# A change to a kernel

A Trainium2 kernel in raw Bass. Each change is traced through the code before it is run; then its result is given, and at the end why.

## The inputs

From the reference program:

~~~python
kernel_name = 'mk_adj_preln_d1_adj_r2_0b76ef'
_drawn_inputs = setup_inputs
def setup_inputs(seed: int=0):
    np.random.seed(seed)
    _w = jnp.asarray
    def _rec_inputs():
        import jax
        import jax.numpy as jnp
        _gk = jax.random.key(seed)
        x = -0.0005207 + 1.001 * jax.random.normal(jax.random.fold_in(_gk, 1), (4096, 128), jnp.float32)
        _w = (1.0 + jnp.arange(4096, dtype=jnp.float32)) ** (-0.5)
        _w = _w / _w.mean()
        _pij = jnp.clip(0.00195312 * _w[:, None] * _w[None, :], 0.0, 1.0)
        _a = jax.random.uniform(jax.random.fold_in(_gk, 2), (4096, 4096)) < _pij
        adj = _a.astype(jnp.int32)
        return (x, adj)
    x, adj = _rec_inputs()
    def _L0_gnn_setup():
        import jax, jax.numpy as jnp
        import numpy as np
        N, IN_DIM, OUT_DIM = (4096, 128, 128)
        NEG_INF = -1000000000.0
        key = jax.random.key(seed)
        k1, k2, k3, k4 = jax.random.split(key, 4)
        X = jax.random.normal(k1, (N, IN_DIM), dtype=jnp.float32)
        A = jax.random.randint(k2, (N, N), 0, 2).astype(jnp.int32)
        W_fc = jax.random.normal(k3, (IN_DIM, OUT_DIM), dtype=jnp.float32) * (1.0 / np.sqrt(IN_DIM))
        b_fc = jnp.zeros((OUT_DIM,), dtype=jnp.float32)
        w_att = jax.random.normal(k4, (2 * OUT_DIM,), dtype=jnp.float32) * (1.0 / np.sqrt(2 * OUT_DIM))
        b_att = jnp.zeros((), dtype=jnp.float32)
        return {'X': X, 'A': A, 'W_fc': W_fc, 'b_fc': b_fc, 'w_att': w_att, 'b_att': b_att}
    _L0_gnn_all = _L0_gnn_setup()
    _L0_gnn_in = {k: v for k, v in _L0_gnn_all.items() if k in ('W_fc', 'b_fc', 'w_att', 'b_att')}
    del _L0_gnn_all
    return {'x': x, 'adj': adj, 'L0_gnn_W_fc': _L0_gnn_in['W_fc'], 'L0_gnn_b_fc': _L0_gnn_in['b_fc'], 'L0_gnn_w_att': _L0_gnn_in['w_att'], 'L0_gnn_b_att': _L0_gnn_in['b_att']}
def setup_inputs(seed=0):
    import zlib
    import numpy as np
    out = dict(_drawn_inputs(seed))
    spreads = {'L0_gnn_b_fc': (0.0, 0.1)}
    factors = {}
    for name, (base, spread) in spreads.items():
        noise = np.random.default_rng([zlib.crc32(name.encode()), seed]).standard_normal(out[name].shape)
        drawn = base * np.exp(spread * noise) if base else spread * noise
        out[name] = jnp.asarray(drawn.astype(out[name].dtype))
    for name, factor in factors.items():
        out[name] = (out[name] * factor).astype(out[name].dtype)
    return out
~~~

## The kernel

This version passes the check below. Parts that the changes do not touch are left out, as marked.

~~~python
from contextlib import ExitStack
import concourse.bass as bass
from concourse import mybir
P = 128
BLOCK = 512
ALU = mybir.AluOpType
ACT = mybir.ActivationFunctionType
BF16 = mybir.dt.bfloat16
F32 = mybir.dt.float32
F32R = mybir.dt.float32r
I32 = mybir.dt.int32
AX_X = mybir.AxisListType.X
RMAX = bass.bass_isa.ReduceOp.max
NEG_INF = -1.0e9
EPS = 1.0e-5
SHIFT = 40.0
LEAST = 2.0 ** -80
MAX_SPREAD = 60.0
LOWEST_SCORE = -9.0e8
HALF_NORM = 5.7
HIGH_BITS = -4096
STEEP = 1000.0
WIDE_ROWS = 16
GROUPS = [(0, 16), (16, 6), (22, 6), (28, 4)]
BANKS = [None, [6, 0, 1, 2, 3, 4], [6, 0, 1, 2, 3, 4], [6, 0, 1, 2]]
RING = 4
MASKS = 6
STEPS = [1, 2, 2, 4]
STAGES = [(0, 4), (4, 8), (8, 16), (16, 32)]
SPANS = [(0, 8), (8, 16), (16, 32)]
def units_of(tiles):
    out = []
    for g, step in enumerate(STEPS):
        out += [(g, t, step) for t in range(0, tiles, step)]
    return out
def gnn_kernel(nc, x, adj_0, adj_1, adj_2, adj_3, adj, w_fc, w_fc_t_and_a, b_a_b_att, out):
    N, D = x.shape
    T = N // P
    PER = BLOCK // P
    CHUNKS = T // PER
    STAGE_OF = [next(k for k, (t0, t1) in enumerate(STAGES) if t0 <= t < t1) for t in range(T)]
    adj_g = [adj_0, adj_1, adj_2, adj_3]
    UNITS = units_of(T)
    FIRST = [min(n for n, u in enumerate(UNITS) if u[0] == g) for g in range(len(GROUPS))]
    COUNT = [sum(u[0] == g for u in UNITS) for g in range(len(GROUPS))]
    LAST = len(UNITS) - 1
    LAST_PAIR = LAST // 2
    LAST_GROUP = len(GROUPS) - 1
    BLOCKS = WIDE_ROWS // PER
    SINGLES = list(range(FIRST[LAST_GROUP] // 2 - 1, LAST_PAIR))
    LAST_ROW, LAST_TILES = GROUPS[LAST_GROUP]
    COLS_OF_LAST = STEPS[LAST_GROUP] * LAST_TILES * P
    PARTS = 4
    PART = COLS_OF_LAST // PARTS
    HALVED = [FIRST[LAST_GROUP], FIRST[LAST_GROUP] + 1]
    PIECES = [4, GROUPS[1][1] - 4, 4, GROUPS[2][1] - 4]
    LATE_STORES = [(16, 20, 1), (20, 24, 3), (24, LAST_ROW, 4)]
    STORES = BLOCKS + len(LATE_STORES) + LAST_TILES
    SPLITS = [(0, 1), (1, 2), (2, 4)] + [(t, t + PER) for t in range(PER, T, PER)]
    assert D == P and all(c % 4 == 0 for c in COUNT)
    def split_of(t):
        return next(i for i, (t0, t1) in enumerate(SPLITS) if t0 <= t < t1)
    COLS = [step * GROUPS[g][1] * P for g, _, step in UNITS]
    WIDE = 2 * (D + 1)
    SHARED = [n for n, u in enumerate(UNITS) if 20 <= n < LAST and n - FIRST[u[0]] >= (4 if u[0] < 3 else 1)]
    def share_of(n):
        return BLOCK if n in SHARED else 0
    def shared_before(n):
        return sum(m < n for m in SHARED)
    def local_of(n):
        return n - FIRST[UNITS[n][0]]
    def closes(n):
        g = UNITS[n][0]
        return 0 < g < LAST_GROUP and local_of(n) >= COUNT[g] - (1 if n // 2 in SINGLES else 2)
    def rows_before(g):
        return GROUPS[g][0] - WIDE_ROWS
    with ExitStack() as ctx:
        def sb(name, shape, dt):
            return ctx.enter_context(nc.sbuf_tensor(name, shape, dt))
        def sem(name):
            return ctx.enter_context(nc.semaphore(name))
        ring = sb("ring", [P, RING, 8 * BLOCK], I32)
        mask = sb("mask", [P, MASKS, 4 * BLOCK], F32R)
        mask_16 = mask[:].rearrange("p m n -> p (m n)").bitcast(BF16).rearrange("p (m n two) -> p m n two", m=MASKS, two=2)
        x_sb = sb("x_sb", [P, T, D], F32)
        relu = sb("relu", [P, T, D], F32)
        features = sb("features", [P, T, 2, D + 1], F32R)
# ... lines 88 to 150 left out
        d_scratch = nc.dram_tensor("d_scratch", [P, T], F32)
        bank = ctx.enter_context(nc.psum_tensor("bank", [P, 8, BLOCK], F32))
        DEN_BANK, OUT_BANK, SMALL_BANK = 4, 5, 7
# ... lines 154 to 158 left out
        ps_gen = bank[:, 3, 0:D]
        w_T_and_a_landed = sem("w_T_and_a_landed")
        w_landed = sem("w_landed")
        line_landed = sem("line_landed")
        x_landed = [sem(f"x_landed{k}") for k in range(len(STAGES))]
        first_landed = [sem(f"first_landed{i}") for i in range(2)]
        pair_landed = [sem(f"pair_landed{c}") for c in range(RING)]
        next_to_last_landed = sem("next_to_last_landed")
        last_landed = [sem(f"last_landed{i}") for i in range(PARTS)]
        cleared = sem("cleared")
        half_steep_ready = sem("half_steep_ready")
        ones_ready = sem("ones_ready")
        pick_set = sem("pick_set")
        constants_ready = sem("constants_ready")
        a_wide_ready = sem("a_wide_ready")
        v_in_psum = sem("v_in_psum")
        vector_chain = sem("vector_chain")
        pool_chain = sem("pool_chain")
        means_ready = sem("means_ready")
        late_means_ready = sem("late_means_ready")
        squares_ready = sem("squares_ready")
        relu_ready = sem("relu_ready")
        v_rows_ready = sem("v_rows_ready")
        lines_in_psum = sem("lines_in_psum")
        lines_ready = sem("lines_ready")
        d_ready = sem("d_ready")
        w_ready = sem("w_ready")
        w_over_std_ready = sem("w_over_std_ready")
        w_cols_ready = sem("w_cols_ready")
        weighted_ready = sem("weighted_ready")
        high_bits_ready = sem("high_bits_ready")
        high_ready = sem("high_ready")
        low_ready = sem("low_ready")
        masks_ready = sem("masks_ready")
        half_masks_ready = sem("half_masks_ready")
        shares_ready = sem("shares_ready")
        last_masks_ready = sem("last_masks_ready")
        sums_done = sem("sums_done")
        sums_copied = sem("sums_copied")
        fours_done = sem("fours_done")
        units_done = sem("units_done")
        row_sums_done = sem("row_sums_done")
        row_sums_copied = sem("row_sums_copied")
        w_parts_ready = sem("w_parts_ready")
        parts_added = sem("parts_added")
        turned = sem("turned")
        turned_ready = sem("turned_ready")
        row_products_done = sem("row_products_done")
        row_products_read = sem("row_products_read")
        bias_added = sem("bias_added")
        den_rows_ready = sem("den_rows_ready")
        den_in_psum = sem("den_in_psum")
        den_read = sem("den_read")
        products_done = sem("products_done")
        results_ready = sem("results_ready")
        last_results_ready = sem("last_results_ready")
        row_sum_ready = sem("row_sum_ready")
        mean_in_psum = sem("mean_in_psum")
        least_mean_ready = sem("least_mean_ready")
        single_landed = [sem(f"single_landed{i}") for i in range(len(SINGLES))]
        low_copied = sem("low_copied")
        last_parts_added = sem("last_parts_added")
        neg_min_ready = sem("neg_min_ready")
        neg_min_all_ready = sem("neg_min_all_ready")
        path_chosen = sem("path_chosen")
        out_stored = sem("out_stored")
        gen_d_ready = sem("gen_d_ready")
        gen_d_stored = sem("gen_d_stored")
        gen_d_landed = sem("gen_d_landed")
        gen_rows_landed = sem("gen_rows_landed")
        gen_tile_free = sem("gen_tile_free")
        gen_setup = sem("gen_setup")
        gen_relu_ready = sem("gen_relu_ready")
        gen_chain = sem("gen_chain")
        gen_scores_ready = sem("gen_scores_ready")
        gen_probs_ready = sem("gen_probs_ready")
        gen_transposed = sem("gen_transposed")
        gen_probs_T_ready = sem("gen_probs_T_ready")
        gen_products = sem("gen_products")
        gen_sums_T_ready = sem("gen_sums_T_ready")
        gen_out_in_psum = sem("gen_out_in_psum")
        gen_result_ready = sem("gen_result_ready")
        gen_out_stored = sem("gen_out_stored")
        x_v = x.rearrange("(p t) d -> p t d", p=P)
        out_v = out.rearrange("(p t) d -> p t d", p=P)
        adj_v = adj.rearrange("(p t) j -> p t j", p=P)
        def unit_landed(engine, n):
            pair = n // 2
            if pair == 0:
                engine.wait_ge(first_landed[n], 16)
            elif n == LAST - 1:
                engine.wait_ge(next_to_last_landed, 16)
            elif pair in SINGLES and n % 2 == 0:
                engine.wait_ge(single_landed[SINGLES.index(pair)], 16)
            else:
                engine.wait_ge(pair_landed[pair % RING], 16 * (pair // RING + (pair % RING > 0)))
        def mask_free(engine, n):
            before = n - MASKS
            if before < 0:
                return
            if UNITS[before][0] == 0:
                engine.wait_ge(fours_done, before // 4 + 1)
            elif closes(before):
                engine.wait_ge(row_sums_done, rows_before(UNITS[before][0] + 1))
            else:
                engine.wait_ge(units_done, sum(UNITS[m][0] > 0 and not closes(m) for m in range(before + 1)))
        block = ctx.enter_context(nc.Block())
        @block.sync
        def _(sp):
            def slot_free(pair):
                after = 2 * (pair - RING) + 2
                sp.wait_ge(masks_ready, after)
                if shared_before(after) > 0:
                    sp.wait_ge(shares_ready, shared_before(after))
            def load_x(k):
                tiles = slice(*STAGES[k])
                sp.dma_start(x_sb[:, tiles, :], x_v[:, tiles, :]).then_inc(x_landed[k], 16)
            load_x(0)
            load_x(1)
            for i in range(2):
                half = slice(i * 4 * BLOCK, (i + 1) * 4 * BLOCK)
                sp.dma_start(ring[:, 0, half], adj_g[0][0][:, half]).then_inc(first_landed[i], 16)
            load_x(2)
            for pair in range(1, LAST_PAIR):
                g, t0, step = UNITS[2 * pair]
                cols = 2 * COLS[2 * pair]
                if pair >= RING:
                    slot_free(pair)
                if pair in SINGLES:
                    half = cols // 2
                    sp.dma_start(ring[:, pair % RING, 0:half], adj_g[g][t0 // (2 * step)][:, 0:half]).then_inc(single_landed[SINGLES.index(pair)], 16)
                    sp.dma_start(ring[:, pair % RING, half:cols],
                                 adj_g[g][t0 // (2 * step)][:, half:cols]).then_inc(pair_landed[pair % RING], 16)
                else:
                    sp.dma_start(ring[:, pair % RING, 0:cols], adj_g[g][t0 // (2 * step)]).then_inc(pair_landed[pair % RING], 16)
                if pair == 2:
                    load_x(3)
            slot_free(LAST_PAIR)
            last_pair = adj_g[LAST_GROUP][COUNT[LAST_GROUP] // 2 - 1]
            sp.dma_start(ring[:, LAST_PAIR % RING, 0:COLS[LAST]], last_pair[:, 0:COLS[LAST]]).then_inc(next_to_last_landed, 16)
            for i in range(PARTS):
                cols = slice(COLS[LAST] + i * PART, COLS[LAST] + (i + 1) * PART)
                sp.dma_start(ring[:, LAST_PAIR % RING, cols], last_pair[:, cols]).then_inc(last_landed[i], 16)
            for k in range(BLOCKS):
                sp.wait_ge(results_ready, k + 1)
                rows = slice(k * PER, (k + 1) * PER)
                sp.dma_start(out_v[:, rows, :], x_sb[:, rows, :]).then_inc(out_stored, 16)
            for t0, t1, pieces in LATE_STORES:
                sp.wait_ge(row_products_read, pieces)
                sp.dma_start(out_v[:, t0:t1, :], x_sb[:, t0:t1, :]).then_inc(out_stored, 16)
            for m in range(1, LAST_TILES, 2):
                row = LAST_ROW + m
                sp.wait_ge(last_results_ready, m + 1)
                sp.dma_start(out_v[:, row, :], x_sb[:, row, :]).then_inc(out_stored, 16)
            sp.wait_ge(path_chosen, 1)
            general = sp.value_load(flag[0:1, 0:1], min_val=0, max_val=1)
            with sp.If(general != 0):
                sp.wait_ge(gen_d_ready, 1)
                sp.dma_start(d_scratch.ap(), d_logit[:]).then_inc(gen_d_stored, 16)
                sp.wait_ge(gen_d_stored, 16)
                sp.dma_start(gen_d, d_scratch.ap().rearrange("p t -> (p t)").partition_broadcast(P)).then_inc(gen_d_landed, 16)
                sp.wait_ge(out_stored, 16 * STORES)
                with sp.Fori(0, T) as s:
                    sp.wait_ge(gen_tile_free, s + 1)
                    sp.dma_start(gen_adj, adj_v[:, bass.ds(s, 1), :].rearrange("p o j -> p (o j)")).then_inc(gen_rows_landed, 16)
                    sp.dma_start(gen_x[:], x_v[:, bass.ds(s, 1), :].rearrange("p o d -> p (o d)")).then_inc(gen_rows_landed, 16)
                    sp.wait_ge(gen_result_ready, s + 1)
                    sp.dma_start(out_v[:, bass.ds(s, 1), :].rearrange("p o d -> p (o d)"), gen_x[:]).then_inc(gen_out_stored, 16)
                    sp.wait_ge(gen_out_stored, s * 16 + 16)
                    sp.sem_inc(gen_tile_free, 1)
            sp.end_ifs()
        @block.gpsimd
        def _(pool):
            nc.gpsimd.memset(ones_row[:], 1.0).then_inc(ones_ready, 1)
            nc.gpsimd.memset(half_steep[:], -0.5 * STEEP).then_inc(half_steep_ready, 1)
            nc.gpsimd.memset(ident[:], 0.0).then_inc(cleared, 1)
            nc.gpsimd.memset(pick[:], 0.0).then_inc(cleared, 1)
            nc.gpsimd.memset(w_cols[:].rearrange("p t c -> p (t c)").bitcast(F32), 0.0).then_inc(cleared, 1)
            pool.wait_ge(w_T_and_a_landed, 16)
            nc.gpsimd.tensor_copy(a_wide[:], a_cols.unsqueeze(2).to_broadcast([P, 2, P])).then_inc(a_wide_ready, 1)
            pool.wait_ge(a_wide_ready, 1)
            pool.wait_ge(cleared, 3)
            for q in range(4):
                nc.gpsimd.memset(pick[32 * q:32 * q + 32, q:q + 1], 1.0).then_inc(pick_set, 1)
            pool.wait_ge(pick_set, 4)
            nc.gpsimd.affine_select(out=ident[:], in_=ident[:], compare_op=ALU.not_equal, fill=1.0, base=0,
                                    pattern=[[-1, P]], channel_multiplier=1).then_inc(constants_ready, 1)
            for k, (t0, t1) in enumerate(STAGES):
                tiles = slice(t0, t1)
                pool.wait_ge(w_ready, k + 1)
                nc.gpsimd.tensor_copy(w_cols[:, tiles, 0], w_j[:, tiles]).then_inc(pool_chain, 1)
                pool.wait_ge(pool_chain, 3 * k + 1)
                nc.gpsimd.tensor_tensor(w_rest[:, tiles], w_j[:, tiles], w_cols[:, tiles, 0], ALU.subtract).then_inc(pool_chain, 1)
                pool.wait_ge(pool_chain, 3 * k + 2)
                nc.gpsimd.tensor_copy(w_cols[:, tiles, 1], w_rest[:, tiles]).then_inc(pool_chain, 1)
                pool.wait_ge(pool_chain, 3 * k + 3)
                nc.gpsimd.tensor_tensor(w_cols[:, tiles, 2], w_rest[:, tiles], w_cols[:, tiles, 1], ALU.subtract).then_inc(w_cols_ready, 1)
            pool.wait_ge(neg_min_ready, 1)
            nc.gpsimd.partition_all_reduce(neg_min_all[:], neg_min[:], P, RMAX).then_inc(neg_min_all_ready, 1)
        @block.scalar
        def _(act):
            act.dma_start(w_T_and_a[:], w_fc_t_and_a).then_inc(w_T_and_a_landed, 16)
            act.dma_start(line[:], b_a_b_att.unsqueeze(0)).then_inc(line_landed, 16)
            act.dma_start(w_sb[:], w_fc).then_inc(w_landed, 16)
            def weigh(u):
                t0, t1 = SPLITS[u]
                if u >= 2:
                    act.wait_ge(low_ready, u - 1)
                for t in range(t0, t1):
                    at = slice((t - t0) * D, (t - t0 + 1) * D)
                    last = nc.scalar.activation(weighted[:, u % 2, at], relu[:, t, :], ACT.Copy, scale=w_over_std[:, t:t + 1])
                last.then_inc(weighted_ready, 1)
            def take_high(u):
                t0, t1 = SPLITS[u]
                act.wait_ge(high_bits_ready, u + 1)
                nc.scalar.copy(features[:, t0:t1, 0, 0:D],
                               high_bits[:, u % 2, 0:(t1 - t0) * D].bitcast(F32).rearrange("p (t d) -> p t d", d=D)).then_inc(high_ready, 1)
            def relu_tiles(t0, t1):
                for t in range(t0, t1):
                    nc.scalar.activation(relu[:, t, :], x_sb[:, t, :], ACT.Relu, bias=neg_mean[:, t:t + 1]).then_inc(relu_ready, 1)
            LATE = SPANS[1][0]
            def late_means(t0, t1):
                if t0 in (SPANS[1][0], SPANS[2][0]):
                    act.wait_ge(x_landed[STAGE_OF[t0]], 16)
                for t in range(t0, t1):
                    nc.scalar.activation(features[:, t, 1, 0:D], x_sb[:, t, :], ACT.Copy, scale=-1.0 / D,
                                         accum_out=neg_mean[:, t:t + 1]).then_inc(late_means_ready, 1)
            def late_squares(t0, t1):
                for t in range(t0, t1):
                    act.wait_ge(late_means_ready, t - LATE + 1)
                    nc.scalar.activation(features[:, t, 0, 0:D], x_sb[:, t, :], ACT.Square, bias=neg_mean[:, t:t + 1],
                                         accum_out=var[:, t:t + 1]).then_inc(squares_ready, 1)
            def row_weights_of(k):
                tiles = slice(*STAGES[k])
                act.wait_ge(d_ready, k + 1)
                nc.scalar.activation(w_j[:, tiles], d_raw[:, tiles], ACT.Exp, bias=shift_minus_bound[:]).then_inc(w_ready, 1)
# ... lines 395 to 436 left out
            def share(n):
                begin, cols = n % 2 * COLS[n], COLS[n]
                part = share_of(n)
                unit_landed(act, n)
                mask_free(act, n)
                nc.scalar.activation(mask[:, n % MASKS, cols - part:cols], ring[:, n // 2 % RING, begin + cols - part:begin + cols],
                                     ACT.Sigmoid, bias=half_steep[:], scale=STEEP).then_inc(shares_ready, 1)
            def copy_row_sums(g):
                if g == 1:
                    act.wait_ge(products_done, BLOCKS)
                else:
                    act.wait_ge(turned, 2 * (g - 1))
                for b in range(GROUPS[g][1]):
                    act.wait_ge(row_sums_done, rows_before(g) + b + 1)
                    nc.scalar.copy(sums[:, b, :], bank[:, BANKS[g][b], 0:WIDE]).then_inc(row_sums_copied, 1)
            def copy_turned(k):
                tiles = PIECES[k]
                act.wait_ge(turned, k + 1)
                if k == 0:
                    act.wait_ge(den_in_psum, 1)
                else:
                    act.wait_ge(row_products_done, k)
                nc.scalar.activation(turned_sums[:, 0:tiles * P], bank[:, OUT_BANK, 0:tiles * P], ACT.Identity,
                                     bias=least_mean[:]).then_inc(turned_ready, 1)
            act.wait_ge(half_steep_ready, 1)
            for n in SHARED:
                g, local = UNITS[n][0], local_of(n)
                if g > 0 and n == SHARED[shared_before(FIRST[g])]:
                    if g == 1:
                        act.wait_ge(mean_in_psum, 1)
                        nc.scalar.activation(least_mean[:], ps_mean[:, 0:1], ACT.Copy, scale=LEAST).then_inc(least_mean_ready, 1)
                        act.wait_ge(least_mean_ready, 1)
                        for b in range(BLOCKS):
                            act.wait_ge(sums_done, b + 1)
                            nc.scalar.activation(sums_T[:, b, :], bank[:, b, :], ACT.Identity, bias=least_mean[:]).then_inc(sums_copied, 1)
                        act.wait_ge(fours_done, COUNT[0] // 4)
                        nc.scalar.copy(den_rows[:], bank[:, DEN_BANK, :]).then_inc(den_rows_ready, 1)
                    else:
                        copy_row_sums(g - 1)
                share(n)
                if (g, local) in ((2, 7), (3, 3)):
                    copy_turned(2 * (g - 2))
                if (g, local) in ((2, 11), (3, 5)):
                    copy_turned(2 * (g - 2) + 1)
            act.wait_ge(turned, 4)
            for b in range(LAST_TILES):
                act.wait_ge(row_sums_done, rows_before(LAST_GROUP) + b + 1)
                nc.scalar.copy(sums[:, b, D:WIDE], bank[:, BANKS[LAST_GROUP][b], D:WIDE]).then_inc(low_copied, 1)
            for m in range(LAST_TILES):
                act.wait_ge(turned, 4 + m + 1)
                nc.scalar.activation(sums[:, m, 0:D], bank[:, BANKS[LAST_GROUP][m], 0:P], ACT.Identity,
                                     bias=least_mean[:]).then_inc(turned_ready, 1)
            for m in range(0, LAST_TILES, 2):
                row = LAST_ROW + m
                act.wait_ge(last_results_ready, m + 1)
                act.dma_start(out_v[:, row, :], x_sb[:, row, :]).then_inc(out_stored, 16)
            act.wait_ge(path_chosen, 1)
            general = act.value_load(flag[0:1, 0:1], min_val=0, max_val=1)
            with act.If(general != 0):
                with act.Fori(0, T) as s:
                    act.wait_ge(gen_scores_ready, s + 1)
                    nc.scalar.activation(gen_prob, gen_score, ACT.Exp, bias=gen_neg_max[:],
                                         accum_out=gen_sum[:]).then_inc(gen_probs_ready, 1)
                    for k in range(CHUNKS):
                        act.wait_ge(gen_transposed, s * CHUNKS + k + 1)
                        if k >= 2:
                            act.wait_ge(gen_products, s * CHUNKS + k - 1)
                        nc.scalar.copy(weighted[:, k % 2, :], ps_transposed[k % 2]).then_inc(gen_probs_T_ready, 1)
                    act.wait_ge(gen_products, s * CHUNKS + CHUNKS)
                    nc.scalar.copy(gen_sums_T, ps_gen_sums).then_inc(gen_sums_T_ready, 1)
            act.end_ifs()
            act.wait_ge(out_stored, 16 * STORES)
        @block.vector
        def _(dve):
            chain = [0]
            def link(ins):
                chain[0] += 1
                ins.then_inc(vector_chain, 1)
                dve.wait_ge(vector_chain, chain[0])
            def mask_unit(n):
                begin = n % 2 * COLS[n]
                cols = COLS[n] - share_of(n)
                unit_landed(dve, n)
                mask_free(dve, n)
                half = 0
                if n in HALVED:
                    half = 2 * LAST_TILES * P
                    nc.vector.tensor_scalar(mask[:, n % MASKS, 0:half], ring[:, n // 2 % RING, begin:begin + half], 0.0, None,
                                            ALU.is_gt).then_inc(half_masks_ready, 1)
                nc.vector.tensor_scalar(mask[:, n % MASKS, half:cols], ring[:, n // 2 % RING, begin + half:begin + cols], 0.0, None,
                                        ALU.is_gt).then_inc(masks_ready, 1)
            def mask_quarter(n, i):
                if i == 0:
                    unit_landed(dve, n)
                    mask_free(dve, n)
                cols = slice(i * BLOCK, (i + 1) * BLOCK)
                last = nc.vector.tensor_scalar(mask[:, n % MASKS, cols], ring[:, n // 2 % RING, (n % 2 * 4 + i) * BLOCK:(n % 2 * 4 + i + 1) * BLOCK],
                                               0.0, None, ALU.is_gt)
                if i == 3:
                    last.then_inc(masks_ready, 1)
            def stats_of(t):
                if t == STAGES[1][0]:
                    dve.wait_ge(x_landed[1], 16)
                return nc.vector.bn_stats(stats[:, t, :], x_sb[:, t, :])
            def dot_of(t):
                if t == 0:
                    dve.wait_ge(v_rows_ready, 1)
                dve.wait_ge(relu_ready, t + 1)
                return nc.vector.scalar_tensor_tensor(out=features[:, t, 1, 0:D], in0=relu[:, t, :], scalar=1.0, in1=v_rows[:, 1, :],
                                                      op0=ALU.mult, op1=ALU.mult, accum_out=d_dot[:, t:t + 1])
            def sum_of_halves():
                tiles = slice(*SPANS[0])
                return nc.vector.tensor_tensor(neg_mean[:, tiles], stats[:, tiles, 4], stats[:, tiles, 1], ALU.add)
            def negative_mean():
                tiles = slice(*SPANS[0])
                return nc.vector.tensor_scalar(neg_mean[:, tiles], neg_mean[:, tiles], -0.5, None, ALU.mult)
            def deviations(k, between):
                tiles = slice(*SPANS[k])
                def step(ins, i):
                    chain[0] += 1
                    ins.then_inc(vector_chain, 1)
                    between(i)
                    dve.wait_ge(vector_chain, chain[0])
                if k == 0:
                    nc.vector.tensor_tensor(mean_diff[:, tiles], stats[:, tiles, 4], stats[:, tiles, 1], ALU.subtract)
                    link(nc.vector.tensor_tensor(var[:, tiles], stats[:, tiles, 2], stats[:, tiles, 5], ALU.add))
                    nc.vector.scalar_tensor_tensor(out=mean_diff[:, tiles], in0=mean_diff[:, tiles], scalar=0.25, in1=mean_diff[:, tiles],
                                                   op0=ALU.mult, op1=ALU.mult)
                    link(nc.vector.tensor_scalar(var[:, tiles], var[:, tiles], 1.0 / D, EPS, ALU.mult, ALU.add))
                    step(nc.vector.tensor_tensor(var[:, tiles], var[:, tiles], mean_diff[:, tiles], ALU.add), 0)
                else:
                    dve.wait_ge(squares_ready, tiles.stop - SPANS[1][0])
                    step(nc.vector.tensor_scalar(var[:, tiles], var[:, tiles], 1.0 / D, EPS, ALU.mult, ALU.add), 0)
                nc.vector.tensor_scalar(minus_half_var[:, tiles], var[:, tiles], -0.5, None, ALU.mult)
                step(nc.vector.tensor_scalar(seed[:, tiles], var[:, tiles].bitcast(I32), 1, None, ALU.logical_shift_right), 1)
                step(nc.vector.tensor_scalar(rstd[:, tiles].bitcast(I32), seed[:, tiles], -1.0, float(0x5F3759DF), ALU.mult, ALU.add), 2)
                for i in range(3, 12, 3):
                    step(nc.vector.tensor_tensor(newton[:, tiles], rstd[:, tiles], rstd[:, tiles], ALU.mult), i)
# ... lines 575 to 577 left out
            def between_0(i):
                if i == 5:
                    dve.wait_ge(v_rows_ready, 1)
                    nc.vector.scalar_tensor_tensor(out=product, in0=v_rows[:, 1, :], scalar=0.0, in1=v_rows[:, 1, :],
                                                   op0=ALU.max, op1=ALU.mult, accum_out=dst_square[:])
                elif 6 <= i < 10:
                    dot_of(i - 6)
                elif i == 10:
                    mask_quarter(0, 0)
            def between_1(i):
                if i < 8:
                    dot_of(8 + i)
            def between_2(i):
                if i < 4:
                    dot_of(16 + i)
                elif i < 8:
                    mask_quarter(12, i - 4)
                else:
                    dot_of(12 + i)
            def scores(k, last_dot=None):
                tiles = slice(*STAGES[k])
                if last_dot is not None:
                    link(last_dot)
                nc.vector.tensor_tensor(d_raw[:, tiles], d_dot[:, tiles], rstd[:, tiles], ALU.mult).then_inc(d_ready, 1)
            def row_weights(k):
                tiles = slice(*STAGES[k])
                dve.wait_ge(w_ready, k + 1)
                nc.vector.tensor_tensor(w_over_std[:, tiles], w_j[:, tiles], rstd[:, tiles], ALU.mult).then_inc(w_over_std_ready, 1)
            def split(u):
                t0, t1 = SPLITS[u]
                cols = (t1 - t0) * D
                dve.wait_ge(weighted_ready, u + 1)
                if u >= 2:
                    dve.wait_ge(high_ready, u - 1)
                nc.vector.tensor_scalar(high_bits[:, u % 2, 0:cols], weighted[:, u % 2, 0:cols].bitcast(I32), HIGH_BITS, None,
                                        ALU.bitwise_and).then_inc(high_bits_ready, 1)
                dve.wait_ge(high_bits_ready, u + 1)
                nc.vector.tensor_tensor(features[:, t0:t1, 1, 0:D], weighted[:, u % 2, 0:cols].rearrange("p (t d) -> p t d", d=D),
                                        high_bits[:, u % 2, 0:cols].bitcast(F32).rearrange("p (t d) -> p t d", d=D),
                                        ALU.subtract).then_inc(low_ready, 1)
            def inverse_of(g):
                r0, width = GROUPS[g]
                rows = slice(r0, r0 + width)
                if g == 0:
# ... lines 622 to 625 left out
                    dve.wait_ge(den_read, 1)
                else:
                    if g < LAST_GROUP:
                        dve.wait_ge(row_sums_copied, rows_before(g + 1))
# ... lines 630 to 632 left out
            def add_parts(g, tiles):
                dve.wait_ge(row_sums_copied, rows_before(g) + tiles[-1] + 1)
                for b in tiles:
                    last = nc.vector.tensor_tensor(sums[:, b, 0:D], sums[:, b, 0:D], sums[:, b, D + 1:WIDE - 1], ALU.add)
                if tiles[-1] in (3, GROUPS[g][1] - 1):
                    last.then_inc(parts_added, 1)
            def products_into(rows, in_bank):
                dve.wait_ge(bias_added, rows[-1] // PER + 1)
                for m, row in enumerate(rows):
                    last = nc.vector.scalar_tensor_tensor(out=x_sb[:, row, :], in0=bank[:, in_bank, m * D:(m + 1) * D],
                                                          scalar=inv_den[:, row:row + 1], in1=x_sb[:, row, :],
                                                          op0=ALU.mult, op1=ALU.add)
                return last
            def block_result(k):
                rows = range(k * PER, (k + 1) * PER)
                dve.wait_ge(products_done, k + 1)
                products_into(rows, (OUT_BANK, SMALL_BANK)[k % 2]).then_inc(results_ready, 1)
            def piece_result(k):
                r0 = GROUPS[1 + k // 2][0] + (4 if k % 2 else 0)
                rows = range(r0, r0 + PIECES[k])
                dve.wait_ge(row_products_done, k + 1)
                products_into(rows, SMALL_BANK).then_inc(row_products_read, 1)
# ... lines 655 to 705 left out
            for n in range(20, LAST):
# ... lines 707 to 721 left out
                for c in {32: [0], 33: [1], 34: [2], 35: [3], 52: [4], 53: [5], 54: [6], 55: [7]}.get(n, []):
                    rows = x_sb[:, c * PER:(c + 1) * PER, :]
                    nc.vector.tensor_tensor(rows, rows, b_row.unsqueeze(1).to_broadcast([P, PER, D]), ALU.add).then_inc(bias_added, 1)
                if n == 22:
# ... lines 726 to 728 left out
                if n in range(22, 22 + CHUNKS):
                    for i in range(PER):
                        t = (n - 22) * PER + i
                        if n == 22:
                            last = nc.vector.tensor_scalar(row_sum[:, i, :], relu[:, t, :], rstd[:, t:t + 1], None, ALU.mult)
                        else:
                            last = nc.vector.scalar_tensor_tensor(out=row_sum[:, i, :], in0=relu[:, t, :], scalar=rstd[:, t:t + 1],
                                                                  in1=row_sum[:, i, :], op0=ALU.mult, op1=ALU.add)
# ... lines 737 to 793 left out
            for m in range(LAST_TILES):
                row = LAST_ROW + m
                dve.wait_ge(row_products_done, 4 + m + 1)
                nc.vector.scalar_tensor_tensor(out=x_sb[:, row, :], in0=bank[:, BANKS[LAST_GROUP][m], 0:D], scalar=inv_den[:, row:row + 1],
                                               in1=x_sb[:, row, :], op0=ALU.mult, op1=ALU.add).then_inc(last_results_ready, 1)
            dve.wait_ge(path_chosen, 1)
            general = dve.value_load(flag[0:1, 0:1], min_val=0, max_val=1)
# ... lines 801 to 839 left out
        def _(pe):
# ... lines 841 to 847 left out
            def masks_of(n):
                if n < LAST:
                    pe.wait_ge(masks_ready, n + 1)
                if n in SHARED:
                    pe.wait_ge(shares_ready, shared_before(n + 1))
# ... lines 853 to 867 left out
            def bank_free(g, b):
                of = BANKS[g][b]
                if g > 1:
                    pe.wait_ge(row_sums_copied, rows_before(g - 1) + BANKS[g - 1].index(of) + 1)
                elif of < BLOCKS:
                    pe.wait_ge(sums_copied, of + 1)
                elif of == DEN_BANK:
                    pe.wait_ge(den_rows_ready, 1)
            def row_sum_of(n, i, b):
                g, t0, _ = UNITS[n]
                t = t0 + i
                if t == 0:
                    bank_free(g, b)
                at = (b * STEPS[g] + i if n == LAST else i * GROUPS[g][1] + b) * P
                last = nc.tensor.matmul(bank[:, BANKS[g][b], 0:WIDE], mask[:, n % MASKS, at:at + P],
                                        features[:, t, :, :].rearrange("p h d -> p (h d)"), start=(t == 0), stop=(t == T - 1))
                if t == T - 1:
                    last.then_inc(row_sums_done, 1)
                return last
            def by_tiles(n):
                g, _, step = UNITS[n]
                if n in HALVED:
                    pe.wait_ge(half_masks_ready, HALVED.index(n) + 1)
                else:
                    masks_of(n)
                for i in range(step):
                    if n in HALVED and i == 2:
                        masks_of(n)
                    for b in range(GROUPS[g][1]):
                        last = row_sum_of(n, i, b)
                last.then_inc(units_done, 1)
            def by_rows(units):
                g, _, step = UNITS[units[0]]
                for n in units:
                    masks_of(n)
                for b in range(GROUPS[g][1]):
                    for n in units:
                        for i in range(step):
                            last = row_sum_of(n, i, b)
                if not closes(units[-1]):
                    last.then_inc(units_done, len(units))
            def denominators(first):
                pe.wait_ge(w_cols_ready, STAGE_OF[UNITS[first][1] + 3] + 1)
                if first == 0:
                    pe.wait_ge(lines_ready, 1)
                for n in range(first, first + 4):
                    t = UNITS[n][1]
                    for q in range(BLOCKS):
                        last = nc.tensor.matmul(bank[32 * q:32 * q + 32, DEN_BANK, :], w_cols[:, t, :],
                                                mask_16[:, n % MASKS, q * BLOCK:(q + 1) * BLOCK, 1],
                                                start=(t == 0), stop=(t == T - 1), tile_position=(0, 32 * q))
                last.then_inc(fours_done, 1)
            def den_columns():
                pe.wait_ge(den_rows_ready, 1)
                for m in range(PER):
                    last = nc.tensor.matmul(bank[:, SMALL_BANK, m * BLOCKS:(m + 1) * BLOCKS], den_rows[:, m * P:(m + 1) * P], pick[:],
                                            start=True, stop=True)
                last.then_inc(den_in_psum, 1)
            def products(k):
                pe.wait_ge(sums_copied, k + 1)
                if k == 1:
                    pe.wait_ge(den_read, 1)
                if k >= 2:
                    pe.wait_ge(results_ready, k - 1)
                for m in range(PER):
                    last = nc.tensor.matmul(bank[:, (OUT_BANK, SMALL_BANK)[k % 2], m * D:(m + 1) * D], sums_T[:, k, m * P:(m + 1) * P], w_sb[:],
                                            start=True, stop=True)
                last.then_inc(products_done, 1)
            def turn(k):
                pe.wait_ge(parts_added, k + 1)
                if k == 0:
                    pe.wait_ge(results_ready, BLOCKS)
                else:
                    pe.wait_ge(turned_ready, k)
                first = 4 if k % 2 else 0
                for m in range(PIECES[k]):
                    last = nc.tensor.transpose(bank[:, OUT_BANK, m * P:(m + 1) * P], sums[:, first + m, 0:D], ident[:])
                last.then_inc(turned, 1)
            def row_products(k):
                pe.wait_ge(turned_ready, k + 1)
                if k == 0:
                    pe.wait_ge(results_ready, BLOCKS)
                else:
                    pe.wait_ge(row_products_read, k)
                for m in range(PIECES[k]):
                    last = nc.tensor.matmul(bank[:, SMALL_BANK, m * D:(m + 1) * D], turned_sums[:, m * P:(m + 1) * P], w_sb[:],
                                            start=True, stop=True)
                last.then_inc(row_products_done, 1)
            for n in range(0, LAST - 1, 2):
                g, local = UNITS[n][0], local_of(n)
                if g == 0:
                    block_sums(n)
                    if n == FIRST[1] - 2:
                        pe.wait_ge(row_sum_ready, 1)
                        nc.tensor.matmul(ps_mean, row_sum[:, 0, :], ones_over_n, start=True, stop=True).then_inc(mean_in_psum, 1)
                    block_sums(n + 1)
                    if n % 4 == 2:
                        denominators(n - 2)
                elif g < LAST_GROUP and (local == 0 or closes(n)):
                    by_rows([n, n + 1])
                elif closes(n + 1):
                    by_tiles(n)
                    by_rows([n + 1])
                else:
                    by_tiles(n)
                    by_tiles(n + 1)
                if g == 0 and n == 30:
                    pe.wait_ge(w_parts_ready, 1)
                    pe.wait_ge(constants_ready, 1)
                    pe.wait_ge(w_landed, 16)
                if g == 1:
                    if local == 0:
                        den_columns()
                    if local in (4, 6, 8, 10):
                        products((local - 4) // 2)
                if g == 2:
                    if local in (4, 8):
                        turn((local - 4) // 4)
                    if local in (6, 10):
                        row_products((local - 6) // 4)
                if g == 3:
                    if local == 0:
                        turn(2)
                    if local == 2:
                        row_products(2)
                        turn(3)
                    if local == 4:
                        row_products(3)
            by_tiles(LAST - 1)
            for b in range(LAST_TILES):
                pe.wait_ge(last_masks_ready, b * PARTS // LAST_TILES + 1)
                for i in range(STEPS[LAST_GROUP]):
                    row_sum_of(LAST, i, b)
            def last_product(m):
                pe.wait_ge(turned_ready, 4 + m + 1)
                nc.tensor.matmul(bank[:, BANKS[LAST_GROUP][m], 0:D], sums[:, m, 0:D], w_sb[:], start=True, stop=True).then_inc(row_products_done, 1)
            for m in range(LAST_TILES):
                pe.wait_ge(last_parts_added, m + 1)
                nc.tensor.transpose(bank[:, BANKS[LAST_GROUP][m], 0:P], sums[:, m, 0:D], ident[:]).then_inc(turned, 1)
            for m in range(LAST_TILES):
                last_product(m)
            pe.wait_ge(path_chosen, 1)
            general = pe.value_load(flag[0:1, 0:1], min_val=0, max_val=1)
            pe.wait_ge(out_stored, 16 * STORES)
            with pe.If(general != 0):
                with pe.Fori(0, T) as s:
                    pe.wait_ge(gen_probs_ready, s + 1)
                    pe.wait_ge(gen_tile_free, s + 1)
                    prob = gen_prob.rearrange("m (p t) -> m t p", t=T)
                    for k in range(CHUNKS + 1):
                        if k < CHUNKS:
                            if k >= 2:
                                pe.wait_ge(gen_probs_T_ready, s * CHUNKS + k - 1)
                            for q in range(PER):
                                last = nc.tensor.transpose(ps_transposed[k % 2][:, q * P:(q + 1) * P],
                                                           prob[:, k * PER + q, :], ident[:])
                            last.then_inc(gen_transposed, 1)
                        if k >= 1:
                            j = k - 1
                            pe.wait_ge(gen_probs_T_ready, s * CHUNKS + j + 1)
                            for q in range(PER):
                                last = nc.tensor.matmul(ps_gen_sums, relu[:, j * PER + q, :], weighted[:, j % 2, q * P:(q + 1) * P],
                                                        start=(j == 0 and q == 0), stop=(j == CHUNKS - 1 and q == PER - 1))
                            last.then_inc(gen_products, 1)
                    pe.wait_ge(gen_sums_T_ready, s + 1)
                    nc.tensor.matmul(ps_gen, gen_sums_T, w_sb[:], start=True, stop=True).then_inc(gen_out_in_psum, 1)
            pe.end_ifs()
def kernel(x, adj, L0_gnn_W_fc, L0_gnn_b_fc, L0_gnn_w_att, L0_gnn_b_att):
    import numpy as np
    import concourse.bacc as bacc
    from concourse.bass_utils import run_bass_kernel_spmd
    x, adj = np.asarray(x), np.asarray(adj)
    w, b = np.asarray(L0_gnn_W_fc), np.asarray(L0_gnn_b_fc)
    a, b_att = np.asarray(L0_gnn_w_att), np.asarray(L0_gnn_b_att)
    n, d = x.shape
    tiles = n // P
    adj_t = adj.reshape(P, tiles, P, tiles).transpose(3, 2, 1, 0).reshape(tiles, P, n)
    parts = {}
    for g, (r0, width) in enumerate(GROUPS):
        step = 2 * STEPS[g]
        part = adj_t[:, :, r0 * P:(r0 + width) * P].reshape(tiles // step, step, P, width * P)
        part = np.ascontiguousarray(part.transpose(0, 2, 1, 3)).reshape(tiles // step, P, 2, STEPS[g] * width * P)
        if g == len(GROUPS) - 1:
            by_rows = part[-1, :, 1, :].reshape(P, STEPS[g], width, P).transpose(0, 2, 1, 3)
            part[-1, :, 1, :] = by_rows.reshape(P, STEPS[g] * width * P)
        parts[f"adj_{g}"] = part.reshape(tiles // step, P, step * width * P)
    arrays = {
        "x": x, **parts, "adj": adj, "w_fc": w,
        "w_fc_t_and_a": np.ascontiguousarray(np.concatenate([w.T, a.reshape(2, d).T], axis=1)),
        "b_a_b_att": np.concatenate([b, a, b_att.reshape(1)]),
    }
    nc = bacc.Bacc("TRN2", target_bir_lowering=False, num_devices=1)
    ins = [nc.dram_tensor(k, v.shape, mybir.dt.from_np(v.dtype), kind="ExternalInput").ap() for k, v in arrays.items()]
    out = nc.dram_tensor("out", x.shape, mybir.dt.from_np(x.dtype), kind="ExternalOutput").ap()
    gnn_kernel(nc, *ins, out)
    return run_bass_kernel_spmd(nc, [arrays], core_ids=[0]).results[0]["out"]
~~~

## The check

Each version is built for the chip and then run in the instruction-level simulator with its race detector on. The run must end, and the outputs must be finite and agree with the reference within bounds. A version can fail by a data race, a semaphore race, a deadlock, NaN or inf, wrong values, a read of memory that it has not written, or a refusal by the build. The simulator fills memory that was never written with NaN and refuses most reads of bytes that still belong to an earlier tile. The race detector takes semaphore waits and drains, with what follows from them, as order. Queue order serves between TensorE's matmuls and transposes, except in the row-tile case below; on another engine it does not order a compute instruction's write after an earlier compute instruction's read, whatever the distance. It also counts as data races, when nothing orders them, two engines on one PSUM bank and 32-partition quadrant, reads included; two matmuls from different row tiles of one tiling mode into one bank and quadrant; and two Pool instructions in which different Q7 cores both read or both write the same 16 partitions, the cores being counted from each operand's start partition. A wait on an engine's compute instruction covers its earlier compute instructions. Most reads of SBUF or PSUM bytes last written under another tensor's name are refused, padding included.

## Change 1, to the kernel above

~~~diff
--- before.py
+++ after.py
@@ -222,6 +222,7 @@
         neg_min_all_ready = sem("neg_min_all_ready")
         path_chosen = sem("path_chosen")
         out_stored = sem("out_stored")
+        last_but_two_stored = sem("last_but_two_stored")
         gen_d_ready = sem("gen_d_ready")
         gen_d_stored = sem("gen_d_stored")
         gen_d_landed = sem("gen_d_landed")
@@ -309,7 +310,7 @@
             for m in range(1, LAST_TILES, 2):
                 row = LAST_ROW + m
                 sp.wait_ge(last_results_ready, m + 1)
-                sp.dma_start(out_v[:, row, :], x_sb[:, row, :]).then_inc(out_stored, 16)
+                sp.dma_start(out_v[:, row, :], x_sb[:, row, :]).then_inc(last_but_two_stored if m == 1 else out_stored, 16)
             sp.wait_ge(path_chosen, 1)
             general = sp.value_load(flag[0:1, 0:1], min_val=0, max_val=1)
             with sp.If(general != 0):
@@ -317,7 +318,8 @@
                 sp.dma_start(d_scratch.ap(), d_logit[:]).then_inc(gen_d_stored, 16)
                 sp.wait_ge(gen_d_stored, 16)
                 sp.dma_start(gen_d, d_scratch.ap().rearrange("p t -> (p t)").partition_broadcast(P)).then_inc(gen_d_landed, 16)
-                sp.wait_ge(out_stored, 16 * STORES)
+                sp.wait_ge(last_but_two_stored, 16)
+                sp.wait_ge(out_stored, 16 * (STORES - 1))
                 with sp.Fori(0, T) as s:
                     sp.wait_ge(gen_tile_free, s + 1)
                     sp.dma_start(gen_adj, adj_v[:, bass.ds(s, 1), :].rearrange("p o j -> p (o j)")).then_inc(gen_rows_landed, 16)
@@ -505,7 +507,8 @@
                     act.wait_ge(gen_products, s * CHUNKS + CHUNKS)
                     nc.scalar.copy(gen_sums_T, ps_gen_sums).then_inc(gen_sums_T_ready, 1)
             act.end_ifs()
-            act.wait_ge(out_stored, 16 * STORES)
+            act.wait_ge(last_but_two_stored, 16)
+            act.wait_ge(out_stored, 16 * (STORES - 1))
         @block.vector
         def _(dve):
             chain = [0]
@@ -1008,7 +1011,7 @@
                 last_product(m)
             pe.wait_ge(path_chosen, 1)
             general = pe.value_load(flag[0:1, 0:1], min_val=0, max_val=1)
-            pe.wait_ge(out_stored, 16 * STORES)
+            pe.wait_ge(last_but_two_stored, 16)
             with pe.If(general != 0):
                 with pe.Fori(0, T) as s:
                     pe.wait_ge(gen_probs_ready, s + 1)
~~~

### Trace

1. The hunks in order.
 - Hunk 1 adds the semaphore `last_but_two_stored`.
 - Hunk 2: in the sync engine's loop `for m in range(1, LAST_TILES, 2)`, the store with m == 1 now increments the new semaphore instead of `out_stored`. The rows and `x_sb` slices are unchanged.
 - Hunk 3: the sync engine's general branch waits for `last_but_two_stored` 16 and `out_stored` 16 * (STORES - 1).
 - Hunk 4: the ScalarE tail gets the same pair of waits.
 - Hunk 5: TensorE, before its `pe.If`, waits only for `last_but_two_stored` 16, no longer for `out_stored` 16 * STORES.

2. Counts. `GROUPS[3] = (28, 4)`, so LAST_ROW = 28 and LAST_TILES = 4. BLOCKS = 16 // 4 = 4, and LATE_STORES has 3 entries. STORES = 4 + 3 + 4 = 11. The sync loop runs m = 1 and 3 (rows 29 and 31); ScalarE stores m = 0 and 2 (rows 28 and 30). After the change `out_stored` gets 4 + 3 + 1 (m = 3) + 2 = 10 increments of 16, which is 160. The waits ask for 16 * 10 = 160. The new semaphore gets one increment of 16 and its waits ask for 16. Every count is reachable, so the totals do not deadlock.

3. Is either semaphore open to a race of different increments? `last_but_two_stored` has one producer and waits for its full value. The remaining `out_stored` waits, on sync and ScalarE, ask for the full total 160, so no subset of the ten DMAs can meet them. The Trainium skill's DMA page says only the full count means that all data landed; both waits are of that form. No other `out_stored` wait is in the printed lines; lines 801 to 839, the vector tail, are left out and may hold one. The diff does not touch them, and a leftover wait for 176 there would hang, but the diff's context shows no such line, so nothing is concluded from it.

4. What did TensorE's old wait protect? It stood before `pe.If` and outside the branch, so on the usual path it merely made TensorE wait for the stores at the end. In the general branch TensorE first does `pe.wait_ge(gen_probs_ready, s + 1)` and `pe.wait_ge(gen_tile_free, s + 1)`. It then writes `ps_transposed`, `ps_gen_sums` and `ps_gen`, and reads `gen_prob`, `ident`, `relu`, `weighted`, `gen_sums_T`, `w_sb`. None of these is `x_sb` by the names; the definitions of `gen_prob` and others lie in left-out lines and may alias older buffers.

5. Is there still order between the stores' reads of `x_sb` and general-path writes? Sync's `gen_adj` load comes after both waits in the branch, so every store has landed before the first adjacency row. `gen_rows_landed` follows from that. `gen_scores_ready` needs the adjacency row by name, made in unseen vector lines, and ScalarE's `gen_probs_ready` needs `gen_scores_ready`. TensorE waits for `gen_probs_ready` s + 1, so its first transpose follows the landed stores through that chain. TensorE writes only PSUM, which DMA cannot touch, so no store conflicts with its output directly. The inputs have spread scores of ordinary size, so the guard is unlikely to set the flag; if the branch is skipped, none of this runs.

6. On the usual path, does the kernel end with every store complete? ScalarE ends with `act.wait_ge(last_but_two_stored, 16)` and `act.wait_ge(out_stored, 16 * (STORES - 1))`, covering all eleven stores. The block end therefore still follows the last store. TensorE's shortened wait only lets it reach the end sooner.

7. Can TensorE's wait hang? The m == 1 store waits for `last_results_ready` 2. VectorE gives that after `row_products_done` 4 + 1 + 1 = 6, which TensorE's `last_product(1)` increments before TensorE waits. TensorE has issued all four products and then waits on `path_chosen`, unchanged. Sync reaches the m == 1 store after the three late stores, whose `row_products_read` counts 1, 3 and 4 come from earlier pieces. No cycle appears.

8. Do the ring semaphores' same-queue issues matter? Two sync DMAs with m = 1 and m = 3 may land in either order, since the Trainium skill's DMA page says completion is not FIFO per issuing engine. With TensorE released after m == 1 alone, m == 3 and rows 28 and 30 may still be in flight. Those DMAs read `x_sb` and write `out`; TensorE touches neither on the skipped path, and step 5 orders the taken one.

9. Is there room for a semaphore? The skill states 256 per NeuronCore. The printed list, with the arrays (3, 2, 4 landed slots, 4 parts, and the singles), stays near a hundred: FIRST[3] = 32 + 16 + 16 less the starting unit count. UNITS holds 32 + 16 + 16 + 8 = 72, FIRST[3] = 64, LAST_PAIR = 35, so SINGLES is 31..34, four entries.

10. Forecast: a pass. The riskiest place is TensorE's early release while three final stores may be in flight. It is closed by ScalarE's final pair of waits and by sync's pair ahead of the general loop, which `gen_probs_ready` carries to TensorE. The unseen vector tail is the remaining doubt.

Verdict before the run: it passes the check (chance of passing: 87 in 100).

### Result

The version passed the check. It also gave the right result on a Trainium2 chip.

## Why change 1 passed

A near version failed with a semaphore race:

~~~text
SemaphoreRace: PE (I-2667) waits for semaphore $177 out_stored >= 144, which can be met by SP (I-156) (incremented it to 16), SP (I-158) (incremented it to 32), SP (I-160) (incremented it to 48), SP (I-162) (incremented it to 64), SP (I-164) (incremented it to 80), SP (I-166) (incremented it to 96), SP (I-168) (incremented it to 112), Activation (I-657) (incremented it to 128), SP (I-170) (incremented it to 144) and also by SP (I-160) (incremented it to 48), SP (I-162) (incremented it to 64), SP (I-164) (incremented it to 80), SP (I-166) (incremented it to 96), SP (I-168) (incremented it to 112), Activation (I-657) (incremented it to 128), SP (I-170) (incremented it to 144), Activation (I-65 [cut]
~~~

From that version to this one:

~~~diff
--- before.py
+++ after.py
@@ -223,4 +223,5 @@
         path_chosen = sem("path_chosen")
         out_stored = sem("out_stored")
+        last_but_two_stored = sem("last_but_two_stored")
         gen_d_ready = sem("gen_d_ready")
         gen_d_stored = sem("gen_d_stored")
@@ -310,5 +311,5 @@
                 row = LAST_ROW + m
                 sp.wait_ge(last_results_ready, m + 1)
-                sp.dma_start(out_v[:, row, :], x_sb[:, row, :]).then_inc(out_stored, 16)
+                sp.dma_start(out_v[:, row, :], x_sb[:, row, :]).then_inc(last_but_two_stored if m == 1 else out_stored, 16)
             sp.wait_ge(path_chosen, 1)
             general = sp.value_load(flag[0:1, 0:1], min_val=0, max_val=1)
@@ -318,5 +319,6 @@
                 sp.wait_ge(gen_d_stored, 16)
                 sp.dma_start(gen_d, d_scratch.ap().rearrange("p t -> (p t)").partition_broadcast(P)).then_inc(gen_d_landed, 16)
-                sp.wait_ge(out_stored, 16 * STORES)
+                sp.wait_ge(last_but_two_stored, 16)
+                sp.wait_ge(out_stored, 16 * (STORES - 1))
                 with sp.Fori(0, T) as s:
                     sp.wait_ge(gen_tile_free, s + 1)
@@ -506,5 +508,6 @@
                     nc.scalar.copy(gen_sums_T, ps_gen_sums).then_inc(gen_sums_T_ready, 1)
             act.end_ifs()
-            act.wait_ge(out_stored, 16 * STORES)
+            act.wait_ge(last_but_two_stored, 16)
+            act.wait_ge(out_stored, 16 * (STORES - 1))
         @block.vector
         def _(dve):
@@ -1009,5 +1012,5 @@
             pe.wait_ge(path_chosen, 1)
             general = pe.value_load(flag[0:1, 0:1], min_val=0, max_val=1)
-            pe.wait_ge(out_stored, 16 * (STORES - 2))
+            pe.wait_ge(last_but_two_stored, 16)
             with pe.If(general != 0):
                 with pe.Fori(0, T) as s:
~~~

The easiest break was TensorE's early release. It now waits with `pe.wait_ge(last_but_two_stored, 16)`. That semaphore has one producer, the m == 1 store, and the wait asks for its whole count. The other ten stores bring `out_stored` to 160, and both remaining printed waits ask for `16 * (STORES - 1)` = 160, also the whole total.

In the near version all eleven stores increment `out_stored` to 176, while TensorE waits for `16 * (STORES - 2)` = 144. The message says that 144 can be met by one set ending in SP (I-170), and also by another that starts at SP (I-160). I-156 to I-168 are seven SP stores, likely the four blocks and three late ones. I-170 is likely row 29 and Activation (I-657) row 28. That second set passes over I-156 and I-158, which are SP's own first two, so for this wait the message gives the stores no fixed order even on one queue, and 144 does not tell which nine have landed.

The deciding rule is the message's: different increments must not be able to meet one wait. The DMA page supports it: completion is not FIFO per issuing engine, and an intermediate count does not tell which bytes landed. ScalarE's final pair of waits still covers all eleven stores. In the general path, sync's pair precedes the loop; whether that path was run is not shown.

The trace in hindsight. The forecast was right. Step 3 decided it: one producer on the new semaphore, and full-total waits on the other. One step has a false number: step 9 says "3, 2, 4 landed slots", but `x_landed` has one entry for each of the four `STAGES`, so 4, 2, 4. The total stays at 96, near a hundred. The same step's "less the starting unit count" takes nothing away: `FIRST[3]` is 32 + 16 + 16 = 64. Step 8's conclusion holds, because TensorE touches neither `x_sb` nor `out`. Steps 3 and 5 leaned on left-out vector lines, and step 5's remark that the flag is unlikely to be set is a guess. The pass settles that no leftover wait for 176 hangs on the path that was run. It does not settle step 5's chain in the general branch, which no shown run proves taken.

To carry over. When an engine is to go on before all stores sharing a semaphore have landed, check that its wait is for the full count of a semaphore whose increments are exactly those it needs, or that each increment the wait does not count is ordered after the wait or after the increments it counts; then recount every other wait on the old semaphore.
